# A change to a kernel

A Trainium2 kernel in raw Bass. Each change is traced through the code before it is run; then its result is given, and at the end why.

## The inputs

From the reference program:

~~~python
kernel_name = 'mk_xattn_seq_d4_seqx_r8_c7eb1f'
~~~

The reference program's inputs, by name, type and shape:

~~~text
x: float32 [4, 256, 256]
ctx_2048: float32 [4, 256, 256]
mask_BxS2_ik0: int32 [4, 256]
mask_1x1xSxS2_fc1: float32 [1, 1, 256, 256]
mask_Bx1xSxS2_ff1: float32 [4, 1, 256, 256]
mask_Bx1xSxS2_ff0: float32 [4, 1, 256, 256]
L0_xattn_q_w: float32 [256, 256]
L0_xattn_q_b: float32 [256]
L0_xattn_kv_w: float32 [256, 512]
L0_xattn_kv_b: float32 [512]
L0_xattn_out_w: float32 [256, 256]
L0_xattn_out_b: float32 [256]
L0_xattn_postnorm_w: float32 [256]
L0_xattn_mlp_w1: float32 [256, 1024]
L0_xattn_mlp_b1: float32 [1024]
L0_xattn_mlp_w2: float32 [1024, 256]
L0_xattn_mlp_b2: float32 [256]
L1_xattn_ln1_scale: float32 [256]
L1_xattn_ln1_offset: float32 [256]
L1_xattn_wq1: float32 [256, 2048]
L1_xattn_bq1: float32 [2048]
L1_xattn_wk1: float32 [256, 2048]
L1_xattn_bk1: float32 [2048]
L1_xattn_wv1: float32 [256, 2048]
L1_xattn_bv1: float32 [2048]
L1_xattn_wo1: float32 [2048, 256]
L1_xattn_bo1: float32 [256]
L1_xattn_bias_k1: float32 [1, 1, 16, 128]
L1_xattn_bias_v1: float32 [1, 1, 16, 128]
L1_xattn_ln2_scale: float32 [256]
L1_xattn_ln2_offset: float32 [256]
L1_xattn_wq2: float32 [256, 2048]
L1_xattn_bq2: float32 [2048]
L1_xattn_wk2: float32 [256, 2048]
L1_xattn_bk2: float32 [2048]
L1_xattn_wv2: float32 [256, 2048]
L1_xattn_bv2: float32 [2048]
L1_xattn_wo2: float32 [2048, 256]
L1_xattn_bo2: float32 [256]
L1_xattn_bias_k2: float32 [1, 1, 16, 128]
L1_xattn_bias_v2: float32 [1, 1, 16, 128]
L1_xattn_ln_mlp_scale: float32 [256]
L1_xattn_ln_mlp_offset: float32 [256]
L1_xattn_w_fc1: float32 [256, 1024]
L1_xattn_b_fc1: float32 [1024]
L1_xattn_w_fc2: float32 [1024, 256]
L1_xattn_b_fc2: float32 [256]
L2_xattn_ln1_s: float32 [256]
L2_xattn_ln1_b: float32 [256]
L2_xattn_w_qkv: float32 [256, 768]
L2_xattn_b_qkv: float32 [768]
L2_xattn_w_ao: float32 [256, 256]
L2_xattn_b_ao: float32 [256]
L2_xattn_ln2_s: float32 [256]
L2_xattn_ln2_b: float32 [256]
L2_xattn_w_q: float32 [256, 256]
L2_xattn_b_q: float32 [256]
L2_xattn_w_kv: float32 [256, 512]
L2_xattn_b_kv: float32 [512]
L2_xattn_w_co: float32 [256, 256]
L2_xattn_b_co: float32 [256]
L2_xattn_ln3_s: float32 [256]
L2_xattn_ln3_b: float32 [256]
L2_xattn_w1: float32 [256, 1024]
L2_xattn_b1: float32 [1024]
L2_xattn_w2: float32 [1024, 256]
L2_xattn_b2: float32 [256]
L3_xattn_Wq: float32 [256, 256]
L3_xattn_bq: float32 [256]
L3_xattn_Wk: float32 [256, 64]
L3_xattn_bk: float32 [64]
L3_xattn_Wv: float32 [256, 64]
L3_xattn_bv: float32 [64]
L3_xattn_Wo: float32 [256, 256]
L3_xattn_bo: float32 [256]
L3_xattn_gamma: float32 [256]
L3_xattn_beta: float32 [256]
~~~

## The kernel

This version passes the check below. Parts that the changes do not touch are left out, as marked.

~~~python
from contextlib import ExitStack
import concourse.bass as bass
from concourse import mybir
ALU = mybir.AluOpType
ACT = mybir.ActivationFunctionType
AX = mybir.AxisListType
F32 = mybir.dt.float32
I32 = mybir.dt.int32
P = 128
B = 4
T = 256
D = 256
KT = D // P
QT = T // P
F = 4 * D
FT = F // P
QUAD = 4
PROBS = 8
TURNED = 12
BIG = -1.0e30
HIGHEST = 3.0e38
SLOT = 32
NORM_AT = 5
G1, H1 = 4, 4
UNITS = G1 * B
HEADS = UNITS * H1
KQ_BANK, T_BANK, PV_BANK, V_BANK, Y_BANK = 2, 4, 6, 7, [3, 5]
K1 = T + 1
COLS = ["q0", "k0", "b10", "post", "ln1s", "ln1o", "ln2s", "ln2o", "lnms", "lnmo", "b11",
        "l2s1", "l2b1", "q2", "k2", "l2s2", "l2b2", "q2c", "k2c", "l2s3", "l2b3", "b12", "q3", "k3",
        "bq1", "bk1", "key1", "bq2", "bk2", "key2"]
WIDTHS = dict.fromkeys(COLS, KT) | dict.fromkeys(["b10", "b11", "b12"], FT) | {"k3": 1} | dict.fromkeys(
    ["bq1", "bk1", "key1", "bq2", "bk2", "key2"], G1 * H1)
ROWS = ["v0", "o0", "m0", "o1", "o2", "m1", "v2", "o2s", "v2c", "o2c", "m2", "v3", "o3", "gamma", "beta"]
COL_AT = {n: sum(WIDTHS[m] for m in COLS[:i]) for i, n in enumerate(COLS)}
NCOL = sum(WIDTHS.values())
class Tally:
    def __init__(self, base, per):
        self.base, self.per = {n: base.get(n, 1) for n in per}, per
    def at(self, name, turn, k=0):
        return turn * self.per[name] + (self.base[name] + k)
    def since(self, name, turn, k):
        return self.at(name, turn, max(k, 0))
class Part:
    def __init__(self, name, b, vrow, orow, w, self_kv, before, norm):
        self.name, self.b, self.vrow, self.orow, self.w, self.self_kv = name, b, vrow, orow, w, self_kv
# ... lines 47 to 57 stand in the diff
        self.vqs = 2 * self.tile_vqs
        self.units = QUAD * self.vqs
        self.count = len(parts) * self.units
        self.tiles = 2 * len(parts)
        self.ktiles = 2 if res == 2 else 1
        self.vw = 256 if res == 2 else 64
        self.uses = self._bank_uses()
    def unit(self, u):
        p, n = divmod(u, self.units)
        i, n = divmod(n, QUAD * self.tile_vqs)
        half, n = divmod(n, QUAD * self.res)
        return p, i, half, n // QUAD, n % QUAD
    def pv_slot(self, vq):
        return QUAD * vq + 10
    def tile_slot(self, tile):
        return self.pv_slot((tile + 1) * self.tile_vqs - 1)
    def y_slot(self, p):
        return self.tile_slot(2 * p + 1) + 4
# ... lines 76 to 89 stand in the diff
        return got + [p for p, x in enumerate(self.parts) if x.norm != "l3" and self.norm_slot(p) == slot]
    def _bank_uses(self):
        out = [(n, 0) for n in self.loads()]
        for slot in range(self.last_slot() + 1):
            out += [("n", p) for p in self.normed(slot)]
            out += [("y", p) for p in range(len(self.parts)) if self.y_slot(p) == slot]
            out += self.projected(slot)
        return out
    def use(self, what, p):
        return self.uses.index((what, p))
    def proj(self, what, p):
        return sum(w != "n" for w, _ in self.uses[:self.use(what, p) + 1])
    def bank_of(self, m):
        return [7, 6, 4, 5, 7][m] if m < len(self.loads()) else 7
    def before(self, m):
        same = [x for x in range(m) if self.bank_of(x) == self.bank_of(m)]
        return self.uses[same[-1]] if same else None
    def evacuated(self, what, p):
        by_scalar = what[0] == "k"
# ... lines 109 to 125 stand in the diff
    l1m=("ln", 1e-5, "lnms", "lnmo", "s"), l21=("ln", 1e-5, "l2s1", "l2b1", "s"),
    l22=("ln", 1e-5, "l2s2", "l2b2", "s"), l23=("ln", 1e-5, "l2s3", "l2b3", "s"), l3t=("raw", 0.0, None, None, "s"),
    l3=("last", 1e-6, None, None, None))
ADDED = [("a0", 0), ("a0", 1), ("a0", 2), ("m0", 0), ("a0", 3), ("m0", 1), ("m0", 2), ("m0", 3)] + [
    (n, b) for n in ("b11", "b12", "m1", "a2") for b in range(B)] + [
    ("a2c", b) for b in range(B)] + [("m2", b) for b in range(B)] + [("a3", b) for b in range(B)]
def build(nc, a):
    ctx = ExitStack()
    with ctx:
# ... lines 135 to 137 left out
        def sem(name):
            if name not in sems:
                sems[name] = ctx.enter_context(nc.semaphore(name))
            return sems[name]
# ... lines 142 to 145 left out
        hT = sb("hT", [P, B, KT, T])
        ctxT = sb("ctxT", [P, B, KT, T])
# ... lines 148 to 152 left out
        w_qkv = [sb(f"w_qkv{i}", [P, 3, KT, D]) for i in range(2)]
        w_o = [sb(f"w_o{i}", [P, 2, D]) for i in range(2)]
        w_m1 = sb("w_m1", [P, KT, F])
        w_m2 = sb("w_m2", [P, FT, D])
        g_qkv = [sb("g_qkv", [P, 3, KT, H1 * P])]
# ... lines 158 to 178 left out
        n = 3 * KT * H1 * P
        g_qkv.append(flat[:, 0:n].rearrange("p (w k d) -> p w k d", w=3, k=KT))
# ... lines 181 to 198 left out
        def row(name):
            return rows[:, ROWS.index(name), :]
        def row2(name):
            return rows[:, ROWS.index(name):ROWS.index(name) + 1, :].to_broadcast([P, QT, D])
        def both(b):
            return slice(b * QT, (b + 1) * QT)
        base = {}
        def stage(turns, per):
            t = Tally(base, per)
            for n, v in per.items():
                base[n] = base.get(n, 1) + turns * v
            return t
        def small_stage(c):
            units, tiles, copies = c.count, c.tiles, sum(c.by_vector(u) for u in range(c.count))
            uses = [w for w, _ in c.uses if w != "n"]
            return stage(1, dict(
                a_maskin0=0 if c.name == "0" else 32, a_maskin1=0 if c.name == "0" else 32, a_mask=5 if c.name == "2" else B,
                a_proj=len(uses), a_kout=sum(w[0] == "k" for w in uses), a_pout=sum(w[0] != "k" for w in uses), a_scores=units,
                a_masked=units if c.kinds == "mult" else 0, a_max=units, a_exp=units, a_t=units,
                a_tout=units - copies, a_toutv=copies, a_pv=units // QUAD, a_inv=tiles, a_recip=tiles, a_rt=tiles,
                a_rout=tiles, a_oout=tiles, a_yout=len(c.parts)))
# ... lines 220 to 225 left out
        def mlp_stage():
            return stage(B, dict(m_h=FT, m_gelu=FT, m_y=1, m_out=1))
        def wide_stage():
            return stage(1, dict(b_kqp=HEADS, b_kq=HEADS, b_vp=2 * UNITS, b_v=2 * UNITS, b_scores=2 * HEADS, b_rmax=HEADS,
                                 b_negmax=HEADS, b_exp=HEADS, b_recip=HEADS, b_probs=HEADS, b_t=HEADS, b_tout=HEADS,
                                 b_pv=HEADS, b_oout=HEADS, b_yh=HEADS, b_yout=UNITS, c_key=G1, c_keyout=G1,
# ... lines 232 to 234 left out
        S["a0"] = small_stage(SMALL[0])
        S["m0"] = mlp_stage()
        S["b11"] = wide_stage()
        S["b12"] = wide_stage()
        S["m1"] = mlp_stage()
        S["a2"] = small_stage(SMALL[1])
        S["m2"] = mlp_stage()
        S["a3"] = small_stage(SMALL[2])
        for name in NORMS:
            S[name] = norm_stage(name)
        base["r_add"] = 1 + len(ADDED)
        def end(st, name, turns=1):
            return S[st].base[name] + turns * S[st].per[name]
        def added(eng, st, b):
            eng.wait_ge(sem("r_add"), 1 + ADDED.index((st, b)) + 1)
        def rows_turned(eng, name, b):
            s = "l_h" + NORMS[name][4]
            eng.wait_ge(sem(s), S[name].at(s, 0, b + 1))
        block = ctx.enter_context(nc.Block())
        @block.sync
# ... lines 255 to 268 stand in the diff
            load(w_o[0][:, :, :], a["wo_0"], "s_const")
            load(x_rows[:, :, :], a["x"], "s_const")
            load(hT[:, 1:B, :, :], a["xT"][1:B].rearrange("b p k t -> p b k t"), "s_rest")
            load(ctxT[:, 1:B, :, :], a["ctxT"][1:B].rearrange("b p k t -> p b k t"), "s_rest")
            load(rows[:, 2:, :].rearrange("p r d -> p (r d)"), a["rows"][:, 2 * D:].to_broadcast([P, (len(ROWS) - 2) * D]), "s_rows")
            def mlp_weights(n):
                load(w_m1[:, :, :], a[f"w1_{n}"], "s_wm")
                load(w_m2[:, :, :], a[f"w2_{n}"], "s_wm")
            def group_weights(j, g):
                bs, side = S[f"b1{j}"], g % 2
                before, n = (bs, g - 1) if g >= 2 else (S["b11"], G1 - 1 + g) if j == 2 else (None, 0)
                if before:
                    sp.wait_ge(sem("b_kqp"), before.at("b_kqp", 0, n * HEADS // G1))
                    sp.wait_ge(sem("b_vp"), before.at("b_vp", 0, n * 2 * B))
                load(g_qkv[side][:, :, :, :], a[f"g{j}"][g], f"c_qkv{side}")
                if before:
                    sp.wait_ge(sem("b_v"), before.at("b_v", 0, n * 2 * B))
                load(g_bv[:, side, :], a[f"gbv{j}"][g].to_broadcast([P, H1 * P]), f"c_bv{side}")
                if before:
                    sp.wait_ge(sem("b_yh"), before.at("b_yh", 0, n * HEADS // G1))
                    sp.wait_ge(sem("c_key"), before.at("c_key", 0, n))
                load(g_o[side][:, :, :], a[f"go{j}"][g], f"c_o{side}")
                load(g_key_v[:, side, :, :], a[f"gkey{j}"][g], f"c_o{side}")
            def mask_load(st, what, b, count):
                side = (b + 1) % 2
                sp.wait_ge(sem("a_max"), count)
# ... lines 295 to 297 left out
            sp.wait_ge(sem("a_scores"), end("a0", "a_scores"))
            group_weights(1, 1)
            sp.wait_ge(sem("m_y"), end("m0", "m_y", B))
# ... lines 301 to 303 left out
            sp.wait_ge(sem("a_yout"), end("a0", "a_yout"))
# ... lines 305 to 307 left out
            a2, a3, n2, n3 = S["a2"], S["a3"], SMALL[1].units, SMALL[2].units
# ... lines 309 to 311 left out
            sp.wait_ge(sem("m_y"), end("m1", "m_y", B))
            mlp_weights(2)
            mask_load(a2, "2c", 1, a2.at("a_max", 0, 4 * n2))
            sp.wait_ge(sem("a_yout"), a2.at("a_yout", 0, 4))
# ... lines 316 to 323 left out
            for b in range(B):
                sp.wait_ge(sem("l_out"), S["l3"].at("l_out", 0, b + 1))
                sp.dma_start(a["out"][b], z[:, both(b), :]).then_inc(sem("l_store"), 16)
            sp.wait_ge(sem("l_store"), end("l3", "l_store"))
        @block.tensor
        def _(pe):
            mm = nc.tensor.matmul
            def turn_rows(name, b, out):
                if NORMS[name][0] == "raw":
                    pe.wait_ge(sem("m_out"), S["m2"].at("m_out", b, 1))
# ... lines 334 to 336 left out
                for q in range(QT):
                    for k in range(KT):
# ... lines 339 to 341 left out
            def attention(c):
                st = S["a" + c.name]
                def keys(p, k, t):
                    x = c.parts[p]
                    src = hT if x.self_kv or t >= QT else ctxT
                    return src[:, x.b, k, t % QT * P:(t % QT + 1) * P]
                def free(use):
                    was = c.before(use)
                    if was and was[0] == "n":
                        name, b = (c.host, B - 1) if was[1] < 0 else (c.parts[was[1]].norm, c.parts[was[1]].b)
                        rows_turned(pe, name, b)
                    elif was:
                        name, count = c.evacuated(*was)
                        pe.wait_ge(sem(name), st.at(name, 0, count))
                def project(what, p, n):
                    x = c.parts[p]
# ... lines 358 to 360 left out
                    if n == 0:
                        free(m)
# ... lines 363 to 368 left out
                    if what == "q":
                        for k in range(KT):
                            last = mm(out[:, n * T:(n + 1) * T], w[:, 0, k, n * P:(n + 1) * P],
                                      hT[:, b, k, :], start=(k == 0), stop=(k == KT - 1))
                    elif what[0] == "k":
                        if c.name == "0" and b == 0:
                            pe.wait_ge(sem("s_ctx"), 16)
                        i = int(what[1]) if c.kv == 4 else n
                        src = [ctxT, hT][n] if c.kv == 4 else hT if x.self_kv else ctxT
                        if i < c.ktiles:
                            for k in range(KT):
                                last = mm(out[:, n * T:(n + 1) * T], w[:, 1, k, i * P:(i + 1) * P],
                                          src[:, b, k, :], start=(k == 0), stop=(k == KT - 1))
                            if i == c.ktiles - 1 and c.kv != 4:
                                last.then_inc(sem("a_proj"), 1)
                    else:
                        for k in range(KT):
                            last = mm(out[:, n * T:n * T + c.vw], keys(p, k, 2 * int(what[1]) + n),
                                      w[:, 2, k, 0:c.vw], start=(k == 0), stop=(k == KT - 1))
                    if n == 1 and (what[0] != "k" or c.kv == 4):
                        last.then_inc(sem("a_proj"), 1)
# ... lines 390 to 398 stand in the diff
                            out = bank[u % QUAD][:, part * T:(part + 1) * T] if c.halves == 1 else bank[u % QUAD][:, :]
                            last = mm(out, q_res[at, p % 2, i * c.res + r, q * P:(q + 1) * P],
                                      kT[at, p % 2, i % c.ktiles, 0:c.kv * P], start=True, stop=True)
                            if part == QT // c.halves - 1:
                                last.then_inc(sem("a_scores"), 1)
                def transposes(u):
                    pe.wait_ge(sem("a_exp"), st.at("a_exp", 0, u + 1))
                    if u >= 2:
                        name, count = c.copied(u - 2)
                        pe.wait_ge(sem(name), st.at(name, 0, count))
                    out = bank[4 + u % 2]
                    for n in range(4):
                        t, q = (n, 0) if c.kv == 4 else (n // 2, n % 2)
# ... lines 412 to 414 left out
                def times_v(vq):
                    for u in range(QUAD * vq, QUAD * (vq + 1)):
                        name, count = c.copied(u)
                        if u == QUAD * vq + 3 or c.by_vector(u) != c.by_vector(u + 1):
                            pe.wait_ge(sem(name), st.at(name, 0, count))
                    tile, first = divmod(vq, c.tile_vqs)
                    if vq % c.vqs == 0:
                        pe.wait_ge(sem("a_pout"), st.at("a_pout", 0, c.evacuated(c.loads()[-1], vq // c.vqs)[1]))
                    if first == 0 and tile > 0:
                        pe.wait_ge(sem("a_oout"), st.at("a_oout", 0, tile))
                    for t in range(c.kv):
                        for u in range(QUAD * vq, QUAD * (vq + 1)):
                            p, i, half, r, j = c.unit(u)
                            if c.res == 2:
# ... lines 429 to 431 left out
                            n = 2 * T // c.kv
                            last = mm(bank[6][SLOT * j:SLOT * (j + 1), half * P:half * P + n], v,
                                      pT[:, u % TURNED, t * n:(t + 1) * n], start=(r == 0 and t == 0),
                                      stop=(r == c.res - 1 and t == c.kv - 1), skip_group_check=True)
# ... lines 436 to 442 left out
                def outputs(p, q):
                    if q == 0:
                        free(c.use("y", p))
                        pe.wait_ge(sem("a_oout"), st.at("a_oout", 0, 2 * p + 2))
                    wo = w_o[c.parts[p].w]
                    for i in range(KT):
                        last = mm(bank[7][:, q * D:(q + 1) * D], oT[:, p % 2, i, q * P:(q + 1) * P], wo[:, i, :],
                                  start=(i == 0), stop=(i == KT - 1))
# ... lines 451 to 457 stand in the diff
                            pe.wait_ge(sem("a_pout"), st.at("a_pout", 0, c.evacuated("q", p)[1]))
                        scores(s)
                    if s == c.turn_lag:
                        pe.wait_ge(sem("a_pout"), st.at("a_pout", 0, c.evacuated(c.loads()[-1], 0)[1]))
                        if c.name == "0":
                            pe.wait_ge(sem("s_const"), 64)
                    for p in c.normed(s):
                        free(c.use("n", p))
                        name, b = (c.host, B - 1) if p < 0 else (c.parts[p].norm, c.parts[p].b)
                        turn_rows(name, b, bank[7])
                    for vq in range(c.count // QUAD):
                        if c.pv_slot(vq) == s:
                            times_v(vq)
                    if 0 <= s - c.turn_lag < c.count:
                        transposes(s - c.turn_lag)
# ... lines 473 to 475 left out
                    for p in range(len(c.parts)):
                        for q in range(QT):
                            if c.y_slot(p) + q == s:
                                outputs(p, q)
                    for n in range(2):
                        for what, p in c.projected(s - n) if s >= n else []:
                            project(what, p, n)
                for what in c.loads():
# ... lines 484 to 486 left out
            def mlp(n, before, own, after=None, c=None):
                st = S[f"m{n}"]
                pe.wait_ge(sem("s_wm"), 32 * (n + 1))
                for b in range(B):
                    for f in range(FT + 2):
                        if b == 0 and after:
                            for s in {1: [2, 3], 2: [4, 5, 6], 4: [7, 8, 9, 10, 11],
                                      8: range(12, c.last_slot() - c.count + 1)}.get(f, []):
                                after(c.count + s)
# ... lines 496 to 503 left out
                        if f < FT:
                            if f == 0:
                                rows_turned(pe, before, b)
                            pe.wait_ge(sem("m_gelu"), st.since("m_gelu", b, f - 3))
                            if b == 0 and f == 2 and n == 1:
                                pe.wait_ge(sem("b_yout"), end("b12", "b_yout"))
                            if b == 0 and f == 0 and n != 1:
                                pe.wait_ge(sem("a_max"), end("a" + c.name, "a_max"))
                            for k in range(KT):
                                last = mm(bank[f % 4][:, 0:T], w_m1[:, k, f * P:(f + 1) * P],
                                          hT[:, b, k, :], start=(k == 0), stop=(k == KT - 1))
                            last.then_inc(sem("m_h"), 1)
                        if f >= 2:
                            if f == 2:
                                pe.wait_ge(sem("m_out"), st.at("m_out", b))
# ... lines 519 to 521 left out
                            pe.wait_ge(sem("m_gelu"), st.at("m_gelu", b, f - 1))
# ... lines 523 to 525 left out
                    last.then_inc(sem("m_y"), 1)
            def wide(j, before, own):
                st = S[f"b1{j}"]
                def weights(name, g, count):
                    pe.wait_ge(sem(f"{name}{g % 2}"), st.at(f"{name}{g % 2}", 0, count * (g // 2 + 1)))
                def kq(n):
# ... lines 532 to 538 left out
                    pe.wait_ge(sem("b_kq"), st.at("b_kq", 0, n))
                    for k in range(KT):
                        mm(out[:, 0:T], g_qkv[g % 2][:, 1, k, h * P:(h + 1) * P], ctxT[:, b, k, :],
                           start=(k == 0), stop=(k == KT - 1))
                    for k in range(KT):
                        last = mm(out[:, T:2 * T], g_qkv[g % 2][:, 0, k, h * P:(h + 1) * P], hT[:, b, k, :],
                                  start=(k == 0), stop=(k == KT - 1))
                    last.then_inc(sem("b_kqp"), 1)
                def values(u, t):
# ... lines 548 to 550 left out
                    pe.wait_ge(sem("b_v"), st.at("b_v", 0, 2 * u + t))
                    for k in range(KT):
                        last = mm(bank[V_BANK][:, :], ctxT[:, b, k, t * P:(t + 1) * P], g_qkv[g % 2][:, 2, k, :],
                                  start=(k == 0), stop=(k == KT - 1))
                    last.then_inc(sem("b_vp"), 1)
                def scores(n):
                    pe.wait_ge(sem("b_kq"), st.at("b_kq", 0, n + 1))
                    pe.wait_ge(sem("b_exp"), st.at("b_exp", 0, n))
# ... lines 559 to 561 left out
                def transposes(n):
                    pe.wait_ge(sem("b_probs"), st.at("b_probs", 0, n + 1))
                    pe.wait_ge(sem("b_tout"), st.at("b_tout", 0, n))
# ... lines 565 to 569 left out
                def times_v(n):
                    u, h = divmod(n, H1)
                    if h == 0:
                        pe.wait_ge(sem("b_v"), st.at("b_v", 0, 2 * u + 2))
                    pe.wait_ge(sem("b_tout"), st.at("b_tout", 0, n + 1))
                    pe.wait_ge(sem("b_oout"), st.at("b_oout", 0, n))
# ... lines 576 to 579 left out
                def project(n):
# ... lines 581 to 584 left out
                    if h == 0:
                        pe.wait_ge(sem("b_yout"), st.at("b_yout", 0, u))
                    pe.wait_ge(sem("b_oout"), st.at("b_oout", 0, n + 1))
# ... lines 588 to 598 left out
                def learned_values(g):
                    pe.wait_ge(sem("b_v"), st.at("b_v", 0, 2 * min(4 * g + 3, 13)))
# ... lines 601 to 612 left out
                if j == 1:
                    pe.wait_ge(sem("m_gelu"), end("m0", "m_gelu", B))
# ... lines 615 to 622 left out
                if j == 1:
                    pe.wait_ge(sem("m_out"), end("m0", "m_out", B))
                for n in range(HEADS):
# ... lines 626 to 629 left out
                    if n == 0:
                        pe.wait_ge(sem("b_v"), st.at("b_v", 0, 2))
# ... lines 632 to 634 left out
                    if h == 0 and u in (2, 6, 10, 12):
                        learned_values([2, 6, 10, 12].index(u))
                    if h == 0 and u > UNITS - B:
                        b = u - (UNITS - B) - 1
                        if u == UNITS - B + 1:
                            pe.wait_ge(sem("b_v"), st.at("b_v", 0, 2 * u + 2))
# ... lines 641 to 644 left out
                    if h in (1, 2) and u + 1 < UNITS:
                        if h == 1 and u == 0:
                            rows_turned(pe, before, B - 1)
                        if h == 1 and u in (2, 6, 10, 12):
                            pe.wait_ge(sem("c_keyout"), st.at("c_keyout", 0, [2, 6, 10, 12].index(u) + 1))
# ... lines 650 to 654 left out
                    if h == H1 - 1 and u > UNITS - B:
                        if u + 1 < UNITS:
                            pe.wait_ge(sem("b_v"), st.at("b_v", 0, 2 * u + 4))
# ... lines 658 to 666 left out
            for s in range(c.count + 2):
                slot(s)
            mlp(0, "l0", "l11", slot, c)
# ... lines 670 to 672 left out
            mlp(1, "l1m", "l21")
            pe.wait_ge(sem("s_w1"), 32)
            rows_turned(pe, "l21", B - 2)
            pe.wait_ge(sem("m_gelu"), end("m1", "m_gelu", B))
            pe.wait_ge(sem("m_out"), end("m1", "m_out", B))
            c = SMALL[1]
            slot = attention(c)
            for s in range(c.count + 2):
                slot(s)
            mlp(2, "l23", "l3t", slot, c)
            pe.wait_ge(sem("s_w1"), 64)
            rows_turned(pe, "l3t", B - 2)
            pe.wait_ge(sem("m_gelu"), end("m2", "m_gelu", B))
            pe.wait_ge(sem("m_out"), end("m2", "m_out", B))
# ... lines 687 to 691 left out
        def _(act):
            def take_rows(name, b, src):
                kind, eps, scale, offset, by = NORMS[name]
                act.wait_ge(sem("l_t"), S[name].at("l_t", 0, b + 1))
                for k in range(KT):
                    last = nc.scalar.activation(hT[:, b, k, :], src[:, k * T:(k + 1) * T], ACT.Identity,
                                                bias=col(offset, k) if offset else 0.0,
                                                scale=col(scale, k) if scale else 1.0)
                last.then_inc(sem("l_hs"), 1)
            def attention(c):
                st = S["a" + c.name]
                def keys(what, p):
                    m = c.use(what, p)
                    act.wait_ge(sem("a_proj"), st.at("a_proj", 0, c.proj(what, p)))
                    if p >= 2:
                        act.wait_ge(sem("a_scores"), st.at("a_scores", 0, (p - 1) * c.units))
                    src, bias = bank[c.bank_of(m)], c.parts[p].kcol
                    if c.kv == 4:
                        i = int(what[1])
                        last = nc.scalar.activation(kT[:, p % 2, i, :], src[:, :], ACT.Identity, bias=col(bias, i))
                    else:
                        for i in range(c.ktiles):
                            last = nc.scalar.activation(kT[:, p % 2, i, 0:T], src[:, i * T:(i + 1) * T], ACT.Identity,
                                                        bias=col(bias, i))
                    last.then_inc(sem("a_kout"), 1)
                def exps(u):
# ... lines 718 to 720 left out
                    if tile >= 2 and u % (c.units // 2) == 0:
                        act.wait_ge(sem("a_recip"), st.at("a_recip", 0, tile - 1))
                    for q in ([half] if c.halves == 2 else range(QT)):
                        s = probs[:, u % PROBS, :] if c.halves == 2 else probs[:, u % PROBS, q * T:(q + 1) * T]
                        k = 0 if c.halves == 2 else q
                        last = nc.scalar.activation(s, s, ACT.Exp, bias=negmax[:, u % PROBS, k:k + 1], scale=-1.0,
                                                    accum_out=sums[:, tile % 2, q, j * c.res + r:j * c.res + r + 1])
                    last.then_inc(sem("a_exp"), 1)
                def turned(u):
                    act.wait_ge(sem("a_t"), st.at("a_t", 0, u + 1))
                    if u >= TURNED:
                        act.wait_ge(sem("a_pv"), st.at("a_pv", 0, (u - TURNED) // QUAD + 1))
                    nc.scalar.activation(pT[:, u % TURNED, :], bank[4 + u % 2][:, :], ACT.Copy).then_inc(sem("a_tout"), 1)
                for what in c.loads():
                    if what[0] == "k":
                        keys(what, 0)
                for slot in range(c.count + c.copy_lag):
                    if slot >= c.copy_lag and not c.by_vector(slot - c.copy_lag):
                        turned(slot - c.copy_lag)
                    if slot < c.count:
                        exps(slot)
                    ahead = slot - 1 + c.turn_lag - c.copy_lag
                    for p in [p for x in range(ahead if slot else 0, ahead + 1) for p in c.normed(x)]:
# ... lines 744 to 753 stand in the diff
                    act.wait_ge(sem("m_y"), st.at("m_y", b))
                    for f in range(FT):
                        act.wait_ge(sem("m_h"), st.at("m_h", b, f + 1))
                        nc.scalar.activation(h1T[:, f, :], bank[f % 4][:, 0:T], gelu,
                                             bias=col(f"b1{n}", f)).then_inc(sem("m_gelu"), 1)
                        if b >= 1 and f == NORM_AT + 1:
                            take_rows(own, b - 1, bank[7])
                    if b == 0 and NORMS[before][4] == "s":
                        take_rows(before, B - 1, bank[7])
            def wide(j, before, own):
                st = S[f"b1{j}"]
                scale = P ** -0.5
                def kq(n):
# ... lines 767 to 774 left out
                    nc.scalar.activation(qT1[:, n % 2, :], src[:, T:2 * T], ACT.Identity, bias=col(f"bq{j}", at))\
                        .then_inc(sem("b_kq"), 1)
                def exps(n):
# ... lines 778 to 780 left out
                    for q in range(QT):
                        last = nc.scalar.activation(probs1[:, n % 2, q, :], bank[q][:, 0:K1], ACT.Exp,
                                                    bias=stats1[:, n % 2, 1, q:q + 1], scale=scale,
                                                    accum_out=stats1[:, n % 2, 2, q:q + 1])
                    last.then_inc(sem("b_exp"), 1)
                def turned(n):
# ... lines 787 to 789 left out
                    nc.scalar.activation(pT1[:, n % 2, :, :].rearrange("p t q -> p (t q)"), bank[T_BANK][:, :],
                                         ACT.Copy).then_inc(sem("b_tout"), 1)
# ... lines 792 to 813 left out
            mlp(0, ACT.Gelu_apprx_tanh, "l0", "l11")
            wide(1, "l11", "l12")
            wide(2, "l12", "l1m")
            mlp(1, ACT.Gelu, "l1m", "l21")
            attention(SMALL[1])
            mlp(2, ACT.Gelu_apprx_tanh, "l23", "l3t")
            attention(SMALL[2])
        def plain_wait(dve):
            dve.sem_inc(sem("e_step"), 1)
        @block.vector
        def _(dve):
            v = nc.vector
            def row_stats(name, b, src):
# ... lines 827 to 839 left out
                if kind == "rms":
                    v.tensor_tensor(ms[:, at], mv[:, at, 0], mv[:, at, 0], ALU.mult).then_inc(sem("l_ms"), 1)
                    dve.wait_ge(sem("l_ms"), st.at("l_ms", 0, b + 1))
                    v.scalar_tensor_tensor(ms[:, at], ms[:, at], eps, mv[:, at, 1], ALU.add, ALU.add)\
                        .then_inc(sem("l_eps"), 1)
                else:
                    v.tensor_scalar(ms[:, at], mv[:, at, 1], eps, None, ALU.add).then_inc(sem("l_eps"), 1)
            def norm_rows(name, b, src):
# ... lines 848 to 851 left out
                if kind == "last":
                    for q in range(b * QT, (b + 1) * QT):
                        last = v.scalar_tensor_tensor(z[:, q, :], src[:, q, :], mv[:, q, 0:1], row("gamma"),
                                                      ALU.subtract, ALU.mult)
# ... lines 856 to 859 left out
                for q in range(b * QT, (b + 1) * QT):
                    if kind == "rms":
                        last = v.tensor_scalar(z[:, q, :], src[:, q, :], rstd[:, q:q + 1], None, ALU.mult)
                    elif kind == "ln":
                        last = v.tensor_scalar(z[:, q, :], src[:, q, :], mv[:, q, 0:1], rstd[:, q:q + 1],
                                               ALU.subtract, ALU.mult)
                    else:
                        last = v.scalar_tensor_tensor(z[:, q, :], z[:, q, :], rstd[:, q:q + 1], row("beta"),
                                                      ALU.mult, ALU.add)
                last.then_inc(sem("l_out" if kind == "last" else "l_z"), 1)
            def take_rows(name, b, src):
                kind, eps, scale, offset, by = NORMS[name]
                dve.wait_ge(sem("l_t"), S[name].at("l_t", 0, b + 1))
                for k in range(KT):
                    last = v.tensor_scalar(hT[:, b, k, :], src[:, k * T:(k + 1) * T], col(scale, k), None, ALU.mult)
                last.then_inc(sem("l_hv"), 1)
            def attention(c):
                st = S["a" + c.name]
                dst = y_rows if c.name == "0" else x_rows
                def queries(p):
                    m, b = c.use("q", p), c.parts[p].b
                    dve.wait_ge(sem("a_proj"), st.at("a_proj", 0, c.proj("q", p)))
                    if p >= 2:
                        dve.wait_ge(sem("a_scores"), st.at("a_scores", 0, (p - 1) * c.units))
                    src = bank[c.bank_of(m)]
                    for i in range(KT):
                        for r in range(c.res):
                            last = v.tensor_scalar(q_res[:, p % 2, i * c.res + r, :], src[:, i * T:(i + 1) * T],
                                                   col(c.parts[p].qcol, i), marks[c.res][:, r:r + 1], ALU.add, ALU.mult)
                    last.then_inc(sem("a_pout"), 1)
                def values(what, p):
                    m = c.use(what, p)
                    dve.wait_ge(sem("a_proj"), st.at("a_proj", 0, c.proj(what, p)))
# ... lines 893 to 896 left out
                    to = v_two if c.res == 2 else v_four
                    src = bank[c.bank_of(m)][:, :].rearrange("p (t w) -> p t w", t=2)[:, :, 0:c.vw]
                    src = src.rearrange("p t (s r d) -> p t s r d", s=n, r=c.res)
                    add = row(c.parts[p].vrow)[:, 0:c.vw].rearrange("p (s r d) -> p s r d", s=n, r=c.res)
                    for r in range(c.res):
                        for x in range(2):
                            out = to[:, p % 2, t + x, r, :].rearrange("p (s r d) -> p s r d", s=n, r=c.res)
                            last = v.tensor_tensor(out[:, :, r, :], src[:, x, :, r, :], add[:, :, r, :], ALU.add)
                    last.then_inc(sem("a_pout"), 1)
                def mask_side(p):
                    x = c.parts[p]
# ... lines 908 to 910 left out
                def times_mask(u):
                    p = c.unit(u)[0]
                    if u % c.units == 0:
                        dve.wait_ge(sem("a_mask"), st.at("a_mask", 0, mask_count(p)))
                    dve.wait_ge(sem("a_scores"), st.at("a_scores", 0, u + 1))
                    if u >= PROBS:
                        dve.wait_ge(sem("a_t"), st.at("a_t", 0, u - PROBS + 1))
                    v.tensor_tensor(probs[:, u % PROBS, :], bank[u % QUAD][:, :],
                                    mask_m[:, mask_side(p), :], ALU.mult).then_inc(sem("a_masked"), 1)
                def maxima(u):
                    p = c.unit(u)[0]
                    if c.kinds == "mult":
                        dve.wait_ge(sem("a_masked"), st.at("a_masked", 0, u + 1))
                    else:
                        if u % c.units == 0:
# ... lines 926 to 930 left out
                    src = out if c.kinds == "mult" else bank[u % QUAD][:, :]
                    n = 2 * T // (3 - c.halves)
                    for q in range(3 - c.halves):
                        at = slice(q * n, (q + 1) * n)
                        last = v.tensor_tensor_reduce(out[:, at], src[:, at], mask_a[:, mask_side(p), at], -c.scale, HIGHEST,
                                                      ALU.add, ALU.min, negmax[:, u % PROBS, q:q + 1])
                    last.then_inc(sem("a_max"), 1)
                def turned(u):
                    dve.wait_ge(sem("a_t"), st.at("a_t", 0, u + 1))
                    if u >= TURNED:
                        dve.wait_ge(sem("a_pv"), st.at("a_pv", 0, (u - TURNED) // QUAD + 1))
                    v.tensor_copy(pT[:, u % TURNED, :], bank[4 + u % 2][:, :]).then_inc(sem("a_toutv"), 1)
                def invert(tile):
                    n = 4 * c.res
                    dve.wait_ge(sem("a_exp"), st.at("a_exp", 0, (tile + 1) * c.units // 2))
# ... lines 946 to 954 left out
                def outputs(tile):
# ... lines 956 to 958 left out
                        dve.wait_ge(sem("a_proj"), st.at("a_proj", 0, c.proj("y", tile // 2 - 2)))
                    dve.wait_ge(sem("a_rout"), st.at("a_rout", 0, tile + 1))
                    v.tensor_tensor(oT[:, tile // 2 % 2, tile % 2, :], bank[6][:, 0:T], recipT[:, :], ALU.mult)\
                        .then_inc(sem("a_oout"), 1)
                def add_outputs(p):
                    x = c.parts[p]
                    added(dve, "a" + x.name, x.b)
                    dve.wait_ge(sem("a_proj"), st.at("a_proj", 0, c.proj("y", p)))
                    yb = dst[:, both(x.b), :]
                    v.tensor_tensor(yb, bank[7][:, :].rearrange("p (q d) -> p q d", q=QT), yb, ALU.add)\
                        .then_inc(sem("a_yout"), 1)
                    dve.wait_ge(sem("a_yout"), st.at("a_yout", 0, p + 1))
                    dve.sem_inc(sem("a_pout"), 1)
                    row_stats(x.norm, x.b, dst)
                queries(0)
                if c.host:
                    norm_rows(c.host, B - 1, x_rows)
                if c.name == "0":
                    dve.wait_ge(sem("s_const"), 64)
                for what in c.loads():
# ... lines 979 to 1001 stand in the diff
                    for s in range(max(slot - 4, 0), slot + 1):
                        for what, p in c.projected(s):
                            if c.after(s + 1) == slot and what == "q":
                                queries(p)
                            elif c.after(s + 1) == slot and what[0] == "v":
                                values(what, p)
            def mlp(n, before, own):
# ... lines 1009 to 1011 left out
                for b in range(B):
# ... lines 1013 to 1015 left out
                    dve.wait_ge(sem("m_y"), st.at("m_y", b, 1))
                    for q in range(QT):
                        xq = x_rows[:, b * QT + q, :]
                        last = v.tensor_tensor(xq, bank[4 + q][:, 0:D], xq, ALU.add)
                    last.then_inc(sem("m_out"), 1)
                    if NORMS[own][0] != "raw":
                        dve.wait_ge(sem("m_out"), st.at("m_out", b, 1))
                        row_stats(own, b, x_rows)
            def wide(j, before, own):
                st = S[f"b1{j}"]
                scale = P ** -0.5
                def values(u, t):
# ... lines 1028 to 1034 left out
                    v.tensor_tensor(v1[:, u % 2, t, :], src[:, :], g_bv[:, g % 2, :], ALU.add).then_inc(sem("b_v"), 1)
                def maxima(n):
# ... lines 1037 to 1041 left out
                    v.tensor_scalar(stats1[:, n % 2, 1, :], stats1[:, n % 2, 0, :], -scale, None,
                                    ALU.mult).then_inc(sem("b_negmax"), 1)
                def normalise(n):
                    u, h = divmod(n, H1)
                    g, b = divmod(u, B)
                    dve.wait_ge(sem("b_exp"), st.at("b_exp", 0, n + 1))
                    v.reciprocal(stats1[:, n % 2, 3, :], stats1[:, n % 2, 2, :]).then_inc(sem("b_recip"), 1)
                    dve.wait_ge(sem("b_recip"), st.at("b_recip", 0, n + 1))
                    for q in range(QT):
                        at = probs1[:, n % 2, q, :]
                        last = v.tensor_scalar(at, at, stats1[:, n % 2, 3, q:q + 1], None, ALU.mult)
# ... lines 1053 to 1057 left out
                def outputs(n):
# ... lines 1059 to 1061 left out
                    v.tensor_copy(oT1[:, n % H1, :], bank[PV_BANK][:, 0:T]).then_inc(sem("b_oout"), 1)
                def add_outputs(u):
# ... lines 1064 to 1067 left out
                    for q in range(QT):
                        xq = x_rows[:, b * QT + q, :]
                        last = v.tensor_tensor(xq, bank[Y_BANK[q]][:, 0:D], xq, ALU.add)
                    last.then_inc(sem("b_yout"), 1)
                    if g == G1 - 1:
                        dve.wait_ge(sem("b_yout"), st.at("b_yout", 0, u + 1))
                        row_stats(own, b, x_rows)
                def learned_values(g):
# ... lines 1076 to 1080 left out
                    v.tensor_tensor(key_out[:, :], bank[V_BANK][0:G1 * H1, 0:D], key_out[:, :],
                                    ALU.add).then_inc(sem("c_keyout"), 1)
# ... lines 1083 to 1088 left out
                for n in range(HEADS):
# ... lines 1090 to 1096 left out
                    if h == 0 and u in (2, 6, 10, 12):
                        learned_values([2, 6, 10, 12].index(u))
# ... lines 1099 to 1107 left out
            mlp(0, "l0", "l11")
            wide(1, "l11", "l12")
            wide(2, "l12", "l1m")
            mlp(1, "l1m", "l21")
            attention(SMALL[1])
            mlp(2, "l23", "l3t")
# ... lines 1114 to 1116 left out
        def _(pool):
# ... lines 1118 to 1121 left out
            def first_mask(b):
                if b >= 2:
                    pool.wait_ge(sem("a_max"), S["a0"].at("a_max", 0, (b - 1) * SMALL[0].units))
                nc.gpsimd.tensor_scalar(mask_a[:, b % 2, 0:T], mask_i[:, b, :], 0.0, BIG, ALU.is_equal, ALU.mult)\
                    .then_inc(sem("a_mask"), 1)
            def additive(c, what, b):
# ... lines 1128 to 1133 left out
                if c.kinds == "mult":
                    ins = nc.gpsimd.tensor_scalar(to, of, -1.0, 10000.0 / c.scale, ALU.add, ALU.mult)
                else:
                    ins = nc.gpsimd.tensor_scalar(to, of, 1.0 / c.scale, 0.0, ALU.mult, ALU.add)
                ins.then_inc(sem("a_mask"), 1)
            def bias(orow, b, dst=x_rows):
                nc.gpsimd.tensor_tensor(dst[:, both(b), :], x_rows[:, both(b), :], row2(orow),
                                        ALU.add).then_inc(sem("r_add"), 1)
# ... lines 1142 to 1153 left out
            bias("o0", 0, y_rows)
            bias("o0", 1, y_rows)
            first_mask(2)
            bias("o0", 2, y_rows)
            pool.wait_ge(sem("s_rows"), 16)
            power("l0", 0)
            bias("m0", 0)
            first_mask(3)
            bias("o0", 3, y_rows)
            for b in range(1, B):
                power("l0", b)
# ... lines 1165 to 1172 left out
            for b in range(B):
                power_and_bias("l21", b, "o2s")
# ... lines 1175 to 1184 left out
            for b in range(B):
# ... lines 1186 to 1188 left out
                pool.wait_ge(sem("l_t"), S["l3t"].at("l_t", 0, b + 1))
# ... lines 1190 to 1195 left out
def _layouts(i):
# ... lines 1197 to 1238 left out
    for j in (1, 2):
# ... lines 1240 to 1243 left out
        kv = np.zeros((G1, P, H1, heads), np.float32)
# ... lines 1245 to 1275 left out
~~~

## The check

Each version is built for the chip and then run in the instruction-level simulator with its race detector on. The run must end, and the outputs must be finite and agree with the reference within bounds. A version can fail by a data race, a semaphore race, a deadlock, NaN or inf, wrong values, a read of memory that it has not written, or a refusal by the build. The simulator fills memory that was never written with NaN and refuses most reads of bytes that still belong to an earlier tile.

## Change 1, to the kernel above

~~~diff
--- before.py
+++ after.py
@@ -47,11 +47,10 @@
         self.before, self.norm = before, norm
         self.qcol, self.kcol = "q" + name, "k" + name
 class Small:
-    def __init__(self, name, parts, kv=KT, res=2, kinds="mult", scale=1.0, group=4, turn_lag=4, copy_lag=4,
+    def __init__(self, name, parts, kv=KT, res=2, kinds="mult", scale=1.0, turn_lag=4, copy_lag=4,
                  vector_copies=(), host=None):
         self.name, self.parts, self.kv, self.res, self.kinds, self.scale = name, parts, kv, res, kinds, scale
-        self.vector_copies, self.group, self.turn_lag, self.copy_lag = vector_copies, group, turn_lag, copy_lag
-        self.host = host
+        self.vector_copies, self.turn_lag, self.copy_lag, self.host = vector_copies, turn_lag, copy_lag, host
         self.dh = SLOT // res
         self.halves = 2 if kv == 4 else 1
         self.tile_vqs = res * self.halves
@@ -76,14 +75,16 @@
     def norm_slot(self, p):
         return self.y_slot(p) + 6
     def after(self, slot):
-        return slot | (self.group - 1)
+        return slot - 1 if self.kinds == "mult" else slot | (QUAD - 1)
+    def invert_slot(self, tile):
+        return (tile + 1) * self.units // 2 + (1 if self.kinds == "mult" else 3)
     def last_slot(self):
-        return self.after(self.norm_slot(len(self.parts) - 1))
+        return self.norm_slot(len(self.parts) - 1) | (QUAD - 1)
     def loads(self):
         return ["q"] + [f"k{i}" for i in range(2 if self.kv == 4 else 1)] + [f"v{i}" for i in range(self.kv // 2)]
     def projected(self, slot):
         p, s = divmod(slot, self.units)
-        at = [2, 6, 14] if len(self.loads()) == 3 else [2, 6, 14, 22, 26]
+        at = [3, 6, 13] if self.kinds == "mult" else [2, 6, 14] if len(self.loads()) == 3 else [2, 6, 14, 22, 26]
         return [(n, p + 1) for n, x in zip(self.loads(), at) if x == s and p + 1 < len(self.parts)]
     def normed(self, slot):
         got = [-1] if slot == 0 and self.host else []
@@ -109,17 +110,18 @@
         mine = sum(w != "n" and (w[0] == "k") == by_scalar for w, _ in self.uses[:self.use(what, p) + 1])
         return ("a_kout" if by_scalar else "a_pout"), mine
     def by_vector(self, u):
-        return u % QUAD in self.vector_copies
+        return u % 8 in self.vector_copies
     def copied(self, u):
         mine = sum(self.by_vector(x) == self.by_vector(u) for x in range(u + 1))
         return ("a_toutv" if self.by_vector(u) else "a_tout"), mine
 SMALL = [
-    Small("0", [Part("0", b, "v0", "o0", 0, False, None, "l0") for b in range(B)], kv=4, kinds="add", scale=1.0 / 16),
+    Small("0", [Part("0", b, "v0", "o0", 0, False, None, "l0") for b in range(B)], kv=4, kinds="add", scale=1.0 / 16,
+          vector_copies=(0, 4)),
     Small("2", [Part("2", b, "v2", "o2s", 1, True, "l21", "l22") for b in range(B)]
           + [Part("2c", b, "v2c", "o2c", 0, False, "l22", "l23") for b in range(B)],
-          scale=0.25, group=2, turn_lag=5, copy_lag=3, host="l21"),
+          scale=0.25, turn_lag=5, copy_lag=3, host="l21"),
     Small("3", [Part("3", b, "v3", "o3", 1, False, "l3t", "l3") for b in range(B)], res=4, kinds="add",
-          scale=8.0 ** -0.5, vector_copies=(0,), host="l3t"),
+          scale=8.0 ** -0.5, vector_copies=(0, 3, 6), host="l3t"),
 ]
 NORMS = dict(
     l0=("rms", 1e-6, "post", None, "v"), l11=("ln", 1e-5, "ln1s", "ln1o", "s"), l12=("ln", 1e-5, "ln2s", "ln2o", "s"),
@@ -255,14 +257,14 @@
         def _(sp):
             def load(dst, src, name):
                 sp.dma_start(dst, src).then_inc(sem(name), 16)
-            for name in sorted(base):
-                sp.sem_inc(sem(name), 1)
             load(w_qkv[0][:, :, :, :], a["w_0"], "s_first")
             load(hT[:, 0, :, :], a["xT"][0], "s_first")
             load(cols[:, :], a["cols"], "s_first")
             load(marks[2][:, :], a["marks2"], "s_first")
             load(marks[4][:, :], a["marks4"], "s_first")
             load(ctxT[:, 0, :, :], a["ctxT"][0], "s_ctx")
+            for name in sorted(base):
+                sp.sem_inc(sem(name), 1)
             load(mask_i[:, :, :].rearrange("p b t -> p (b t)"), a["mask"].to_broadcast([P, B * T]), "s_mask")
             load(rows[:, 0:2, :].rearrange("p r d -> p (r d)"), a["rows"][:, 0:2 * D].to_broadcast([P, 2 * D]), "s_const")
             load(ident[:, :], a["ident"], "s_const")
@@ -390,9 +392,9 @@
                 def scores(first):
                     free = "a_masked" if c.kinds == "mult" else "a_max"
                     if first >= QUAD:
-                        pe.wait_ge(sem(free), st.at(free, 0, first + c.group - QUAD))
+                        pe.wait_ge(sem(free), st.at(free, 0, first))
                     for part in range(QT // c.halves):
-                        for u in range(first, first + c.group):
+                        for u in range(first, first + QUAD):
                             p, i, half, r, j = c.unit(u)
                             at = slice(SLOT * j, SLOT * (j + 1))
                             q = half if c.halves == 2 else part
@@ -451,7 +453,7 @@
                     if q == 1:
                         last.then_inc(sem("a_proj"), 1)
                 def slot(s):
-                    if s < c.count and s % c.group == 0:
+                    if s < c.count and s % QUAD == 0:
                         if s % c.units == 0:
                             p, n = s // c.units, [w for w in c.loads() if w[0] == "k"][-1]
                             pe.wait_ge(sem("a_kout"), st.at("a_kout", 0, c.evacuated(n, p)[1]))
@@ -744,10 +746,9 @@
                         name, b = (c.host, B - 1) if p < 0 else (c.parts[p].norm, c.parts[p].b)
                         if NORMS[name][4] == "s":
                             take_rows(name, b, bank[7])
-                    if slot >= 1:
-                        for what, p in c.projected(slot - 1):
-                            if what[0] == "k":
-                                keys(what, p)
+                    for what, p in c.projected(ahead) if ahead >= 0 else []:
+                        if what[0] == "k":
+                            keys(what, p)
             def mlp(n, gelu, before, own):
                 st = S[f"m{n}"]
                 for b in range(B):
@@ -979,23 +980,25 @@
                     if what[0] == "v":
                         values(what, 0)
                 if c.kinds == "mult":
-                    times_mask(0)
+                    for u in range(QUAD):
+                        times_mask(u)
                 for slot in range(c.last_slot() + 1):
                     if slot < c.count:
-                        if c.kinds == "mult" and slot + 1 < c.count:
-                            times_mask(slot + 1)
                         maxima(slot)
+                        if c.kinds == "mult" and slot % QUAD == 3 and slot + 1 < c.count:
+                            for u in range(slot + 1, slot + 1 + QUAD):
+                                times_mask(u)
                     if 0 <= slot - c.copy_lag < c.count and c.by_vector(slot - c.copy_lag):
                         turned(slot - c.copy_lag)
                     for tile in range(c.tiles):
-                        if (tile + 1) * c.units // 2 + 3 == slot:
+                        if c.invert_slot(tile) == slot:
                             invert(tile)
                         if c.after(c.tile_slot(tile)) == slot:
                             outputs(tile)
                     for p, x in enumerate(c.parts):
                         if c.after(c.y_slot(p) + 1) == slot:
                             add_outputs(p)
-                        if c.y_slot(p) + 5 == slot:
+                        if c.after(c.y_slot(p) + 1) + 2 == slot:
                             norm_rows(x.norm, x.b, dst)
                         if c.after(c.norm_slot(p)) == slot and NORMS[x.norm][4] == "v":
                             take_rows(x.norm, x.b, bank[7])
~~~

### Trace

1. The diff, hunk by hunk.
   - `Small.__init__`: `group` is gone.
   - `after` becomes `slot - 1` for "mult" and `slot | 3` otherwise. `invert_slot` and `last_slot` are reworked, and "mult" projects at `[3, 6, 13]`.
   - `by_vector` tests `u % 8`. Stage 0 copies on Vector for (0, 4), stage 3 for (0, 3, 6). This touches `a_tout`, `a_toutv`, `pT` and banks 4, 5.
   - SP: the starting `sem_inc` of every name in `base` moves behind the `s_first` and `s_ctx` loads.
   - `scores` and `slot`: four units at a time, banks 0..3.
   - ACT: `keys` is taken at `projected(ahead)`.
   - Vector: `times_mask` runs in fours after `maxima`; `invert`, `outputs`, `add_outputs` and `norm_rows` move.

2. Stage 2 geometry: res 2 and halves 1 give tile_vqs 2, vqs 4, units 16, count 128. `tile_slot(t)` = 8t+14, `y_slot(p)` = 16p+26, `norm_slot(p)` = 16p+32. Modulo 16, bank 7 is used by n at 0, q at 3-4, k at 6-7, y at 10-11, v at 13-14. The `uses` list is built in that order. Vector's evacuations run q at 3, y at 10, v at 13, the same order as `a_pout` counts. `last_slot` = 144|3 = 147.

3. Can `scores` and `times_mask` block each other? Vector slot 3 does `maxima(3)`, then `times_mask(4..7)`, which needs `scores(4)` in PE slot 4. That waits for `a_masked` of 4 units, met by the four masks before the loop. Middle trip, Vector slot 11: units 12..15 need `a_t` for unit 7, from PE slot 12. `scores(12)` there needs 12 masked, met in Vector slot 7. `transposes(7)` needs exp 7 and copy 5, both reachable. Last trip: `slot + 1 < c.count` stops it at 127. The `a_t` wait also frees `probs` and `negmax`, since transpose u-8 waits for exp u-8. This closes.

4. Does `after` = slot-1 make Vector wait for a PE slot it blocks? `outputs(t)` in Vector slot 8t+13 needs PE slot 8t+14. The scores there need masks through unit 8t+11, made in slot 8t+7, and `times_v` needs copies through 8t+7, which ACT reaches in slot 8t+10. `add_outputs` in slot 16p+26 needs PE slot 16p+27, whose transpose is unit 16p+22. `queries` in slot 3 needs PE slot 4; `values` in 13 needs PE 14. None needs a later maximum or mask. `norm_rows` in slot 16p+28 precedes PE slot 16p+32. This closes for the printed waits.

5. `invert` moves to slot 8t+9 and waits for exp 8t+7. ACT slot 8t+7 first copies unit 8t+4, PE slot 8t+9, whose masks exist. Its further waits, and the place of the reciprocal's transpose, are left out. Even a PE slot 8t+13 would need only transpose 8t+8, whose maximum precedes.

6. ACT keys: in stage 2 `ahead` = slot+1, so k at PE slot 6 is taken in ACT slot 5. It waits for PE slot 7, where `transposes(2)` needs exp 2 and copy 0. Both exist. For stages 0 and 3 `ahead` = slot-1, as the removed lines had. This closes.

7. Vector copies. Stage 0, quad 0..3 is T F F F: `times_v` waits at u=0 and u=3. Stage 3, quad 0..3 is T F F T, waiting at 0, 2, 3; quad 4..7 is F F T F, waiting at 5, 6, 7. Each engine's last copy in a quad is covered, and bank reuse waits for `copied(u - 2)`. Is there a cycle at stage 0, slot 48? `turned(44)` needs PE slot 48, where `turn_rows` comes first and needs `l_z`. `norm_rows` ran in slot 43+2 = 45. Bank 7 was then last used by k1 at 46-47, taken by ACT in slot 47. No cycle. In stage 3, `turned(43)` in slot 47 precedes the v evacuation, and PE transposes before projecting. The stage's copy totals come from the same `by_vector`, so bases agree.

8. Now the moved increments. Every tally begins at 1: `base.get(n, 1)`, and SP supplies that 1. Formerly SP incremented all names before issuing any load. A wait on `s_first` therefore ordered its reader after those increments. Now `load(w_qkv[0]...)`, through `cols`, `marks` and `ctxT[:, 0]`, is issued first, and the increments follow. Does anything still order PE's first increments after SP's?

9. PE's first work is the loads loop of stage 0. The q projection reads `w_qkv[0]`, `hT[:, 0]`; the k projections print `pe.wait_ge(sem("s_ctx"), 16)`. Both semaphores are filled by DMAs issued before the `sem_inc` loop. The first uses go to banks 7, 6, 4, 5, so `free(m)` finds no earlier use for q, k0, k1, v0. Each ends in `last.then_inc(sem("a_proj"), 1)`. Some lines of `project` are left out, so a further wait there cannot be excluded; no printed one supplies the order.

10. Vector's `queries(0)` waits for `a_proj` >= 1 + 1 = 2. The intended pair is SP's 1 and q's 1. Two PE increments, q and k0, also give 2 with SP's still missing. ACT's `keys("k0", 0)` waits for 3, which SP+q+k0 or q+k0+k1 meets. So different increments can meet one wait. Is the data still safe? Missing SP's increment only forces more PE work first, and the Trainium skill (page TensorE: Matmul & The Clock Gate) says matmuls complete in program order. So values stay right, but the wait no longer has a unique set of increments.

11. Could timing hide it? The first loads are large and the SP increments short, so on the actual timeline SP probably wins. That is not an order: issuing a DMA on SP does not hold its completion behind SP's later instructions. A detector working by happens-before reports it; one that looks only at reached values might not. `s_mask`, `s_const` and later loads are issued after the increments, so Pool's mask work remains ordered.

12. Weighing: the slot schedule, Vector copies and bank reuse close with no cycle or data race in the printed lines. The one opened edge is the start value of the semaphores, met in the first microseconds at `a_proj`, ahead of everything else. The forecast is a semaphore race, with real doubt over how strictly a harmless overcount is judged.

Verdict before the run: it fails with a semaphore race (chance of passing: 42 in 100).

### Result

The version failed with a semaphore race.

~~~text
SemaphoreRace: DVE (I-12926) waits for semaphore $112 a_proj >= 2, which can be met by SP (I-68) (incremented it to 1), PE (I-239) (incremented it to 2) and also by PE (I-239) (incremented it to 2), PE (I-245) (incremented it to 3), PE (I-251) (incremented it to 4): on hardware the wait may pass after either.
~~~

## Trying a fix

Steps 8 to 10 found this: DVE's `a_proj >= 2` counts SP's start increment and PE's first, while PE I-245 can replace SP I-68. One repair is to order SP's loop before PE's work: issue it before the last `s_first` load, whose full count PE likely awaits.

~~~diff
--- before.py
+++ after.py
@@ -262,8 +262,8 @@
             load(cols[:, :], a["cols"], "s_first")
             load(marks[2][:, :], a["marks2"], "s_first")
+            for name in sorted(base):
+                sp.sem_inc(sem(name), 1)
             load(marks[4][:, :], a["marks4"], "s_first")
             load(ctxT[:, 0, :, :], a["ctxT"][0], "s_ctx")
-            for name in sorted(base):
-                sp.sem_inc(sem(name), 1)
             load(mask_i[:, :, :].rearrange("p b t -> p (b t)"), a["mask"].to_broadcast([P, B * T]), "s_mask")
             load(rows[:, 0:2, :].rearrange("p r d -> p (r d)"), a["rows"][:, 0:2 * D].to_broadcast([P, 2 * D]), "s_const")
~~~

The `marks[4]` and `ctxT` loads now follow the increments, so a wait for all five `s_first` loads, 80, orders its reader after them, and `s_ctx` does so for both key projections. Four large or small loads still go first. The remaining risk is a left-out wait on less than the full `s_first`, or a fault in the reworked slots that this race hid; steps 3 to 7 found none, so a pass is likely. Chance of passing: 85 in 100.

The patched version passed the check.

The run confirms that no race, deadlock or wrong value remains in the simulator; the patched version was not run on a chip. The patch cures the fault: four loads still precede the increments, and only `marks[4]` and `ctxT[:, 0]` follow them again. That PE awaits all five `s_first` loads was a guess at left-out lines, and the pass fits it. The reported wait does not need the guess: the printed `s_ctx` wait now orders k0's increment, and those after it, behind SP's loop, and program order puts them after q's.

## Why change 1 failed

The deciding rule is the checker's: an increment that a wait did not count, and that can stand in for one that it counted, must be ordered after the wait, or after the increments that it counted. PE I-245 comes after PE I-239, but it is ordered after neither SP I-68 nor the wait. Before the change SP ran its loop ahead of every load, so each load's completion put its reader behind the starting 1.

A chip would likely be unharmed (not run). Each threshold built on `Tally` includes SP's 1, so its absence only delays a wait, and SP's loop has no wait in it.

The trace in hindsight. Steps 8 to 10 decided the case, and they hold: the base of 1, the moved loop, and `a_proj` >= 2 reachable by PE alone.

The result settles step 11's doubt. The message shows SP reaching 1 and PE then reaching 2, so SP came first on the simulated timeline as guessed, and the checker still objects.

Step 9 left open a further wait in `project`; the message shows that none supplies the order at this wait. Step 5 left waits around `invert` open; the patched version keeps the same slot schedule and passes. No second fault showed.

To carry over. When an initial semaphore increment moves behind DMA issues, check for each count whether a producer released by those DMAs can increment it before the initial one, and whether its increments alone can reach a waiter's threshold.
